# A change to a kernel

A Trainium2 kernel in Tile for eight cores. Each change is traced through the code before it is run; then its result is given, and at the end why.

## The inputs

From the reference program:

~~~python
kernel_name = 'mk_xattn_ffn_d2_seqx_r8_c8e7ea'
~~~

The reference program's inputs, by name, type and shape, before any split over the cores:

~~~text
x: bfloat16 [8, 128, 256]
ctx_2048: bfloat16 [8, 128, 256]
L0_xattn_ssm_kernel: bfloat16 [16, 256]
L0_xattn_D: bfloat16 [16]
L0_ffn_Wr: bfloat16 [256, 8]
L0_ffn_Wg: bfloat16 [8, 256, 256]
L0_ffn_Wu: bfloat16 [8, 256, 256]
L0_ffn_Wd: bfloat16 [8, 256, 256]
L1_xattn_theta_w: bfloat16 [64, 128]
L1_xattn_theta_b: bfloat16 [64]
L1_xattn_phi_w: bfloat16 [64, 128]
L1_xattn_phi_b: bfloat16 [64]
L1_xattn_g_w: bfloat16 [64, 128]
L1_xattn_g_b: bfloat16 [64]
L1_xattn_ln_gamma: bfloat16 [64, 256]
L1_xattn_ln_beta: bfloat16 [64, 256]
L1_xattn_out_w: bfloat16 [128, 64]
L1_xattn_out_b: bfloat16 [128]
L1_ffn_gate_w: bfloat16 [32, 256]
L1_ffn_w11: bfloat16 [32, 128, 256]
L1_ffn_w33: bfloat16 [32, 128, 256]
L1_ffn_w22: bfloat16 [32, 256, 128]
L1_ffn_sw1: bfloat16 [256, 256]
L1_ffn_sw2: bfloat16 [256, 256]
L1_ffn_sw3: bfloat16 [256, 256]
~~~

## The kernel

This version passes the check below.

~~~python
from concourse import mybir
import concourse.bass as bass
from concourse.kernels.custom_comms import mesh
A = mybir.ActivationFunctionType
O = mybir.AluOpType
X = mybir.AxisListType.X
BF = mybir.dt.bfloat16
HF = mybir.dt.float16
F32 = mybir.dt.float32
G = [list(range(8))]
S8 = ("core_a", "core_b", "hbm")
def input_shard_spec():
    r = {n: (S8, None, None) for n in ("x", "ctx_2048", "L1_ffn_w11", "L1_ffn_w33", "L1_ffn_w22")}
    for n in ("L1_ffn_sw1", "L1_ffn_sw3", "L1_ffn_sw2"):
        r[n] = (S8, None)
    return r
def kernel(tc, ins, outs):
    nc = tc.nc
    E = mybir.EngineType
    with tc.tile_pool(name="sb", bufs=1) as sb, tc.tile_pool(name="wk", bufs=2) as wk, tc.tile_pool(
        name="ps", bufs=2, space=bass.MemoryType.PSUM
    ) as ps, tc.tile_pool(name="acc", bufs=1, space=bass.MemoryType.PSUM) as accp, tc.tile_pool(
        name="dr", bufs=1, space=bass.MemoryType.DRAM
    ) as dr:
        wallA = sb.tile([128, 8, 4, 4, 128], BF, name="wallA")
        wallB = sb.tile([128, 8, 4, 256], BF, name="wallB")
        wallS = sb.tile([128, 8, 2, 96], BF, name="wallS")
        every = sb.tile([128, 8, 256], BF, name="every")
        with tc.collective(
            replica_groups=G, shared_outs=[wallA[:], wallB[:], wallS[:], every[:]], sems=7
        ) as co, tc.manual_schedule(engines={E.PE, E.Activation, E.Pool, E.DVE, E.SP}):
            body(tc, ins, outs, sb, wk, ps, accp, dr, wallA, wallB, wallS, every, co)
W1 = 4
W3 = (6, 2, 1, 1, 2, 2, 6, 6)
def body(tc, ins, outs, sb, wk, ps, accp, dr, wallA, wallB, wallS, every, co):
    nc = tc.nc
    V, S, P, T = nc.vector, nc.scalar, nc.gpsimd, nc.tensor
    ld = nc.sync.dma_start
    cnt = [0]
    def mtile(shape, dt, tag="m"):
        cnt[0] += 1
        return ps.tile(shape, dt, name=f"pm{cnt[0]}", tag=tag)
    def sbt(name, shape, dt):
        return sb.tile(shape, dt, name=name)
    ssm = ins["L0_xattn_ssm_kernel"]
    pad = dr.tile([2, 256], BF, name="pad")
    s_ap, p_ap = ssm[:, :], pad[:, :]
    ctx = sbt("ctx", [128, 256], BF)
    ld(ctx[:], ins["ctx_2048"][0])
    x0 = sbt("x0", [128, 256], BF)
    TT = sbt("TT", [128, 16, 256], BF)
    def loadTT(lo, hi):
        ld(TT[:, lo:hi, :], bass.AP(s_ap.tensor, s_ap.offset + lo * 256 - 127, [[1, 128], [256, hi - lo], [1, 256]]))
    loadTT(1, 4)
    ld(x0[:], ins["x"][0])
    ld(pad[:, :], ssm[0:1, :].to_broadcast([2, 256]))
    for k in (4, 8, 12):
        loadTT(k, k + 4)
    ld(TT[:, 0, :], bass.AP(p_ap.tensor, p_ap.offset + 129, [[1, 128], [1, 256]]))
    raw = {}
    for n in ("w11", "w33", "w22"):
        raw[n] = sbt("raw" + n, [128, 4 * 256], BF)
    def ownload(n):
        ld(raw[n][:].rearrange("p (e d) -> p e d", e=4), ins["L1_ffn_" + n].rearrange("e i d -> i e d"))
    ownload("w11")
    ownload("w33")
    wr = sbt("wr", [128, 2, 8], BF)
    ld(wr[:], ins["L0_ffn_Wr"].rearrange("(c p) e -> p c e", p=128))
    Wg, Wu, Wd = (sbt(n, [128, 8, 2, 256], BF) for n in ("Wg", "Wu", "Wd"))
    shst = sbt("shst", [128, 256], BF)
    thph = sbt("thph", [128, 128], BF)
    small = [(shst[k * 32 : k * 32 + 32, :], ins["L1_ffn_" + n][:, :]) for k, n in enumerate(("sw1", "sw3", "sw2", "gate_w"))]
    small += [(thph[k * 64 : k * 64 + 64, :], ins["L1_xattn_" + n][:, :]) for k, n in enumerate(("theta_w", "phi_w"))]
    gamma, beta = sbt("gamma", [128, 128], BF), sbt("beta", [128, 128], BF)
    for t, n in ((gamma, "L1_xattn_ln_gamma"), (beta, "L1_xattn_ln_beta")):
        for c in range(2):
            small.append((t[c * 64 : c * 64 + 64, :], ins[n][:, c * 128 : c * 128 + 128]))
    for half in range(2):
        for t, n in ((Wg, "L0_ffn_Wg"), (Wu, "L0_ffn_Wu"), (Wd, "L0_ffn_Wd")):
            ld(t[:, half * 4 : half * 4 + 4], ins[n][half * 4 : half * 4 + 4].rearrange("e (c p) i -> p e c i", p=128))
            for _ in range(2):
                if small:
                    ld(*small.pop(0))
    ld(
        raw["w22"][:].rearrange("p (e c i) -> p e c i", e=4, c=2),
        ins["L1_ffn_w22"].rearrange("e (c p) i -> p e c i", p=128),
    )
    ident = sbt("ident", [128, 128], BF)
    P.memset(ident[:], 1.0)
    P.affine_select(ident[:], ident[:], pattern=[[-1, 128]], compare_op=O.is_equal, fill=0.0, base=0, channel_multiplier=1)
    msk = sbt("msk", [128, 128], BF)
    P.memset(msk[:], 1.0)
    P.affine_select(msk[:], msk[:], pattern=[[1, 128]], compare_op=O.is_ge, fill=0.0, base=-127, channel_multiplier=1)
    Dc = sbt("Dc", [128, 1], BF)
    P.dma_start(Dc[:], ins["L0_xattn_D"][:].unsqueeze(1).to_broadcast([16, 8]))
    bd = sbt("bd", [128, 16, 8], BF)
    P.memset(bd[:], 1.0)
    P.affine_select(bd[:], bd[:], pattern=[[-8, 16], [0, 8]], compare_op=O.is_ge, fill=0.0, base=0, channel_multiplier=1)
    P.affine_select(bd[:], bd[:], pattern=[[8, 16], [0, 8]], compare_op=O.is_ge, fill=0.0, base=7, channel_multiplier=-1)
    mhalf = sbt("mhalf", [128, 1], F32)
    V.memset(mhalf[:], -0.5)
    fz = sbt("fz", [128, 512], BF)
    V.memset(fz[:], 0.5)
    onesr = sbt("onesr", [128, 256], BF)
    V.memset(onesr[:], 1.0)
    def warm(t, n):
        for _ in range(n):
            T.matmul(t[:], fz[:, 0:128], fz[:], start=True, stop=True, skip_group_check=True)
    onesF = sbt("onesF", [128, 128], F32)
    V.memset(onesF[:], 1.0 / 128.0)
    dmy = sbt("dmy", [128, 4], F32)
    S.activation(dmy[:, 0:1], mhalf[:], A.Silu)
    identh = sbt("identh", [128, 128], HF)
    V.tensor_copy(identh[:], ident[:])
    ident256 = sbt("ident256", [128, 128], BF)
    V.tensor_scalar(ident256[:], ident[:], 256.0, None, op0=O.mult)
    identF = sbt("identF", [128, 128], F32)
    V.tensor_copy(identF[:], ident[:])
    ident16 = sbt("ident16", [128, 128], BF)
    V.tensor_scalar(ident16[:], ident[:], 16.0, None, op0=O.mult)
    def lnstats(src, k):
        st = sbt(f"st{k}", [128, 6], F32)
        V.bn_stats(st[:], src)
        mv = sbt(f"mv{k}", [128, 2], F32)
        V.bn_aggr(mv[:], st[:])
        rs = sbt(f"rs{k}", [128, 1], F32)
        V.tensor_scalar(mv[:, 1:2], mv[:, 1:2], 1e-5, None, op0=O.add)
        P.tensor_tensor(rs[:], mv[:, 1:2], mhalf[:], op=O.pow)
        return mv, rs
    def center(src, mv, k):
        xc = sbt(f"xc{k}", [128, 256], HF)
        V.tensor_scalar(xc[:], src, mv[:, 0:1], None, op0=O.subtract)
        return xc
    def normT(xc, rs, k):
        dgr = sbt(f"dgr{k}", [128, 128], HF)
        V.tensor_scalar(dgr[:], identh[:], rs[:], None, op0=O.mult)
        d = [sbt(f"xnT{k}{c}", [128, 128], HF) for c in range(2)]
        for c in range(2):
            pt = mtile([128, 128], F32)
            T.matmul(pt[:], xc[:, c * 128 : (c + 1) * 128], dgr[:], start=True, stop=True)
            (V.tensor_copy if c == 0 else S.copy)(d[c][:], pt[:])
        return d
    def transpose2(src, name, copy):
        pt = mtile([128, 2, 128], HF)
        for c in range(2):
            T.transpose(pt[:, c, :], src[:, c * 128 : (c + 1) * 128], identh[:])
        d = sbt(name, [128, 2, 128], HF)
        copy(d[:], pt[:])
        return d
    wt = accp.tile([128, 512], F32, name="wt", tag="acc2")
    warm(wt, 3)
    crev = sbt("crev", [128, 2, 128], BF)
    V.tensor_copy(crev[:, 0, :], ctx[:, 127::-1])
    V.tensor_copy(crev[:, 1, :], ctx[:, 255:127:-1])
    ctp = mtile([128, 2, 128], F32)
    for c in range(2):
        T.matmul(ctp[:, c, :], crev[:, c, :], ident[:], start=True, stop=True)
    ctxT = sbt("ctxT", [128, 2, 128], HF)
    S.mul(ctxT[:], ctp[:], 0.25)
    q = sbt("q", [128, 256], HF)
    kv = [sbt(f"kv{c}", [128, 16, 8, 8], HF) for c in range(2)]
    def mkkv(e, c, hf):
        cc = ctxT[:, c, hf * 64 : hf * 64 + 64].rearrange("p (h i) -> p h i", i=8)
        e.tensor_tensor(
            kv[c][:, hf * 8 : hf * 8 + 8],
            cc.unsqueeze(3).to_broadcast([128, 8, 8, 8]),
            cc.unsqueeze(2).to_broadcast([128, 8, 8, 8]),
            op=O.mult,
        )
    def mask(e, k):
        lo = k * 4
        hi = k * 4 + 4
        e.tensor_tensor(
            TT[:, lo:hi, 0:128], TT[:, lo:hi, 0:128], msk[:].unsqueeze(1).to_broadcast([128, hi - lo, 128]), op=O.mult
        )
    mkkv(P, 1, 1)
    st0 = sbt("st0", [128, 6], F32)
    V.bn_stats(st0[:], x0[:])
    mkkv(V, 0, 0)
    mv0 = sbt("mv0", [128, 2], F32)
    V.bn_aggr(mv0[:], st0[:])
    V.tensor_scalar(mv0[:, 1:2], mv0[:, 1:2], 1e-5, 256.0, op0=O.add, op1=O.mult)
    rq = sbt("rq", [128, 1], F32)
    P.tensor_tensor(rq[:], mv0[:, 1:2], mhalf[:], op=O.pow)
    mkkv(V, 1, 0)
    bdD = sbt("bdD", [128, 128], BF)
    V.tensor_scalar(bdD[:], bd[:].rearrange("p a b -> p (a b)"), Dc[:], None, op0=O.mult)
    V.tensor_scalar(q[:], x0[:], mv0[:, 0:1], rq[:], op0=O.subtract, op1=O.mult)
    mkkv(P, 0, 1)
    for k in range(4):
        mask(V, k)
    wq = sbt("wq", [128, 256], HF)
    P.tensor_tensor(wq[:], ctx[:], q[:], op=O.mult)
    owz = sbt("owz", [128, 2, 128], BF)
    P.memset(owz[:], 0.0)
    gwn = sbt("gwn", [64, 128], BF)
    P.dma_start(gwn[:], ins["L1_xattn_g_w"][:, :])
    outw = sbt("outw", [128, 2, 64], BF)
    ow_ap = ins["L1_xattn_out_w"][:, :]
    P.dma_start(outw[:], bass.AP(ow_ap.tensor, ow_ap.offset, [[64, 128], [0, 2], [1, 64]]))
    sm = {}
    for n, r in (("theta_b", 64), ("phi_b", 64)):
        sm[n] = sbt(n, [r, 1], BF)
        P.dma_start(sm[n][:], ins["L1_xattn_" + n][:].unsqueeze(1))
    warm(wt, 6)
    qT = transpose2(q, "qT", S.copy)
    xr = accp.tile([128, 256], F32, name="xr", tag="acc")
    T.matmul(xr[:], ident[:], x0[:], start=True, stop=False, skip_group_check=True)
    prod = sbt("prod", [128, 2, 8, 16, 8], HF)
    for hf in range(2):
        for lc in range(2):
            yt = mtile([128, 8, 8, 8], F32, tag="g" if lc == 0 else "u")
            for h in (1, 2, 3, 4, 5, 6, 7, 0):
                hh = hf * 8 + h
                o = yt[:, h].rearrange("p i j -> p (i j)")
                r0 = kv[0][:, hh].rearrange("p i j -> p (i j)")
                r1 = kv[1][:, hh].rearrange("p i j -> p (i j)")
                if lc == 0:
                    T.matmul(o, TT[:, hh, 0:128], r0, start=True, stop=True)
                else:
                    T.matmul(o, TT[:, hh, 128:256], r0, start=True, stop=False)
                    T.matmul(o, TT[:, hh, 0:128], r1, start=False, stop=True)
            qv = qT[:, lc, hf * 64 : hf * 64 + 64].rearrange("p (h i) -> p h i", i=8)
            V.tensor_tensor(
                prod[:, lc, :, hf * 8 : hf * 8 + 8, :].rearrange("p i h j -> p h i j"),
                yt[:],
                qv.unsqueeze(3).to_broadcast([128, 8, 8, 8]),
                op=O.mult,
            )
    dps = mtile([128, 256], F32)
    T.matmul(dps[:], bdD[:], wq[:], start=True, stop=True)
    dsb = sbt("dsb", [128, 256], HF)
    S.copy(dsb[:], dps[:])
    dt_ = sbt("dt_", [128, 256], HF)
    P.tensor_tensor(dt_[:], dsb[:], ctx[:], op=O.mult)
    ownA = sbt("ownA", [128, 4, 4, 128], BF)
    ownB = sbt("ownB", [128, 4, 256], BF)
    def owntr(hf):
        pt = mtile([128, 2, 4, 128], BF)
        for k in range(2):
            for w in range(2):
                for dc in range(2):
                    o = (hf * 2 + k) * 256 + dc * 128
                    T.transpose(pt[:, k, w * 2 + dc, :], raw[("w11", "w33")[w]][:, o : o + 128], ident[:])
        S.copy(ownA[:, hf * 2 : hf * 2 + 2], pt[:])
    owntr(0)
    for lc in range(2):
        if lc == 1:
            T.matmul(xr[:], ident16[:], dt_[:], start=False, stop=False, skip_group_check=True)
        for i in range(8):
            T.matmul(
                xr[:, lc * 128 : lc * 128 + 128],
                prod[:, lc, i].rearrange("p h j -> p (h j)"),
                ident256[:],
                start=False,
                stop=(i == 7),
                skip_group_check=True,
            )
    mv1, rs1 = lnstats(xr[:], 1)
    outbr, gbr = sbt("outbr", [1, 128], BF), sbt("gbr", [1, 64], BF)
    P.dma_start(outbr[:], ins["L1_xattn_out_b"][:].unsqueeze(0))
    P.dma_start(gbr[:], ins["L1_xattn_g_b"][:].unsqueeze(0))
    xc1 = center(xr[:], mv1, 1)
    smp = mtile([128, 576], BF, tag="u")
    T.transpose(smp[:, 0:128], thph[:], ident[:])
    T.transpose(smp[:, 128:192], gwn[:], ident[:64, :64])
    T.transpose(smp[:, 192:320], outw[:].rearrange("p c l -> p (c l)"), ident[:])
    for dc in range(2):
        T.transpose(smp[:, 320 + dc * 128 : 448 + dc * 128], shst[:, dc * 128 : dc * 128 + 128], ident[:])
    smT = sbt("smT", [128, 192], BF)
    S.copy(smT[:], smp[:, 0:192])
    owntr(1)
    thp = mtile([64, 256], F32, tag="u")
    T.matmul(thp[:], smT[:, 0:64], ctx[:], start=True, stop=True)
    warm(wt, W1)
    xn1T = normT(xc1, rs1, 1)
    ownS = sbt("ownS", [128, 2, 96], BF)
    gaT = sbt("gaT", [128, 2, 32], BF)
    shv = smp[:, 320:576].rearrange("p (c f) -> p c f", c=2)
    S.copy(ownS[:], shv[:, :, 0:96])
    for c in range(2):
        S.copy(owz[c * 64 : c * 64 + 64, c, :], smp[c * 64 : c * 64 + 64, 192:320])
    theta = sbt("theta", [64, 256], HF)
    V.tensor_scalar(theta[:], thp[:], sm["theta_b"][:], None, op0=O.add)
    V.tensor_copy(gaT[:], shv[:, :, 96:128])
    def bcast(dst, src_, k, pat):
        co.remote_dma_broadcast_einops(dst, src_, remote_sem=co.sems[k], repeat=pat)
        co.wait_inc(co.sems[k], 16, acquire=[dst])
    def bcastA(k):
        bcast(wallA[:, :, 2 * k : 2 * k + 2], ownA[:, 2 * k : 2 * k + 2], k, "R p k a f -> S p R k a f")
    lp = mtile([128, 8], F32)
    for c in range(2):
        T.matmul(lp[:], xn1T[c][:], wr[:, c, :], start=(c == 0), stop=(c == 1))
    def up0(e2, mid=None):
        pts = []
        for W, tag in ((Wg, "g"), (Wu, "u")):
            pt = mtile([128, 2, 2, 128], F32, tag=tag)
            pts.append(pt)
            for e in range(2):
                for c in range(2):
                    for hc in range(2):
                        T.matmul(
                            pt[:, c, e, :],
                            W[:, e2 * 2 + e, hc, c * 128 : c * 128 + 128],
                            xn1T[hc][:],
                            start=(hc == 0),
                            stop=(hc == 1),
                        )
            if tag == "g" and mid:
                mid()
        return pts
    lg = lp
    m8 = sbt("m8", [128, 8], F32)
    V.max(m8[:], lg[:])
    nb = sbt("nb", [128, 1], F32)
    V.tensor_scalar(nb[:], m8[:, 0:1], m8[:, 1:2], -0.5, op0=O.add, op1=O.mult)
    th0 = sbt("th0", [128, 8], F32)
    S.activation(th0[:], lg[:], A.Tanh, bias=nb[:])
    sel = sbt("sel", [128, 8], F32)
    V.tensor_scalar(sel[:], lg[:], m8[:, 1:2], 0.5, op0=O.is_ge, op1=O.mult)
    c0 = sbt("c0", [128, 8], HF)
    V.scalar_tensor_tensor(c0[:], th0[:], 1.0, sel[:], op0=O.add, op1=O.mult)
    cb0 = sbt("cb0", [128, 8, 128], BF)
    fl = lambda t: t[:].rearrange("p c e t -> p c (e t)")
    def silu0(gp, up, evac):
        sg = wk.tile([128, 2, 2, 128], BF, name="sg", tag="sg")
        S.activation(sg[:], gp[:], A.Silu)
        if evac:
            us = wk.tile([128, 2, 2, 128], HF, name="us", tag="us")
            S.copy(us[:], up[:])
            up = us
        return sg, up
    def act0c(sg):
        V.tensor_scalar(sg[:], sg[:], 7.0, -7.0, op0=O.min, op1=O.max)
    def act0m(su):
        hu = wk.tile([128, 2, 2, 128], BF, name="hu", tag="hu")
        V.tensor_tensor(hu[:], su[0][:], su[1][:], op=O.mult)
        return hu
    def act0b(hu, e2, eng):
        cbv = cb0[:, e2 * 2 : e2 * 2 + 2, :].rearrange("p e t -> p (e t)").unsqueeze(1).to_broadcast([128, 2, 256])
        hc_ = sbt(f"hc_{e2}", [128, 2, 2, 128], BF)
        eng.tensor_tensor(fl(hc_), fl(hu), cbv, op=O.mult)
        return hc_
    def down0(e2, hc_):
        for e in range(2):
            for c in range(2):
                T.matmul(
                    xr[:],
                    hc_[:, c, e, :],
                    Wd[:, e2 * 2 + e, c, :],
                    start=False,
                    stop=(e2 == 3 and e == 1 and c == 1),
                    skip_group_check=True,
                )
    def cbc0(qd):
        cp = mtile([128, 4, 128], F32)
        for e in range(4):
            T.matmul(cp[:, e, :], c0[:, qd * 4 + e : qd * 4 + e + 1].to_broadcast([128, 128]), ident[:], start=True, stop=True)
        cps.append(cp)
    cps = []
    def cbe(qd):
        V.tensor_copy(cb0[:, qd * 4 : qd * 4 + 4, :], cps[qd][:])
    p0 = up0(0)
    sg0 = silu0(*p0, True)
    p1 = up0(1)
    cbc0(0)
    cbc0(1)
    sg1 = silu0(*p1, True)
    act0c(sg0[0])
    cbe(0)
    h0 = act0b(act0m(sg0), 0, V)
    p2 = up0(2)
    act0c(sg1[0])
    m1 = act0m(sg1)
    h1 = act0b(m1, 1, P)
    bcast(wallS[:], ownS[:], 3, "R p a f -> S p R a f")
    bcastA(0)
    bcastA(1)
    sg2 = silu0(*p2, True)
    p3 = up0(3)
    cbe(1)
    act0c(sg2[0])
    h2 = act0b(act0m(sg2), 2, P)
    sg3 = silu0(*p3, False)
    S.activation(dmy[:, 1:2], mhalf[:], A.Exp)
    act0c(sg3[0])
    h3 = act0b(act0m(sg3), 3, V)
    for e2, h_ in enumerate((h0, h1, h2, h3)):
        down0(e2, h_)
    mv2, rs2 = lnstats(xr[:], 2)
    xc2 = center(xr[:], mv2, 2)
    pt = mtile([128, 4, 256], BF, tag="u")
    for k in range(4):
        for c in range(2):
            o = k * 256 + c * 128
            T.transpose(pt[:, k, c * 128 : c * 128 + 128], raw["w22"][:, o : o + 128], ident[:])
    S.copy(ownB[:], pt[:])
    bcast(wallB[:], ownB[:], 2, "R p a f -> S p R a f")
    pgT = sbt("pgT", [128, 128], HF)
    V.tensor_scalar(pgT[:], smT[:, 64:192], rs2[:], None, op0=O.mult)
    wt2 = mtile([128, 512], F32)
    warm(wt2, W3[0])
    php = mtile([64, 256], F32)
    T.matmul(php[:], pgT[:, 0:64], xc2[:], start=True, stop=True)
    warm(wt2, W3[1])
    phi = sbt("phi", [64, 256], HF)
    V.tensor_scalar(phi[:], php[:], sm["phi_b"][:], None, op0=O.add)
    scp = mtile([128, 2, 256], F32, tag="g")
    for c in range(2):
        T.matmul(scp[:, c, :], theta[:, c * 128 : c * 128 + 128], phi[:], start=True, stop=True)
    gxp = mtile([128, 2, 64], F32)
    for c in range(2):
        T.matmul(gxp[:, c, :], xc2[:, c * 128 : c * 128 + 128], pgT[:, 64:128], start=True, stop=False)
        T.matmul(gxp[:, c, :], onesr[0:1, 0:128], gbr[:], start=False, stop=True)
    gx = sbt("gx", [128, 2, 65], HF)
    P.memset(gx[:, :, 64:65], 1.0)
    S.copy(gx[:, :, 0:64], gxp[:])
    stp = mtile([128, 2, 256], F32, tag="u")
    for sc in range(2):
        T.matmul(stp[:, sc, :], phi[:, sc * 128 : sc * 128 + 128], theta[:], start=(sc == 0), stop=False, skip_group_check=True)
    wt3 = accp.tile([128, 512], F32, name="wt3", tag="acc2")
    warm(wt3, W3[2])
    s13 = sbt("s13", [128, 2, 2, 256], BF)
    for wi in range(2):
        P.tensor_copy(
            s13[:, wi].rearrange("p a (r f) -> p r a f", f=32), wallS[:, :, :, wi * 32 : wi * 32 + 32]
        )
    nmx = sbt("nmx", [128, 2], BF)
    V.tensor_reduce(nmx[:], scp[:], axis=X, op=O.max, negate=True)
    pT = sbt("pT", [128, 2, 256], BF)
    for sc in range(2):
        for c in range(2):
            T.matmul(
                stp[:, sc, c * 128 : c * 128 + 128],
                nmx[:, c : c + 1].to_broadcast([128, 128]),
                ident[:],
                start=False,
                stop=True,
                skip_group_check=True,
            )
    S.activation(pT[:], stp[:], A.Exp)
    T.matmul(xr[:], ident[:], ctx[:], start=False, stop=False, skip_group_check=True)
    T.matmul(xr[:], outbr[:], onesr[0:1, :], start=False, stop=False, skip_group_check=True)
    warm(wt3, W3[3])
    ttps = []
    for c in range(2):
        ttp = mtile([128, 65], F32)
        for sc in range(2):
            T.matmul(ttp[:], pT[:, sc, c * 128 : c * 128 + 128], gx[:, sc, :], start=(sc == 0), stop=(sc == 1))
        ttps.append(ttp)
    rsm = sbt("rsm", [128, 2], F32)
    for c in (1, 0):
        V.reciprocal(rsm[:, c : c + 1], ttps[c][:, 64:65])
    tt = sbt("tt", [128, 2, 64], HF)
    S.mul(tt[:, 1, :], ttps[1][:, 0:64], rsm[:, 1:2])
    V.tensor_scalar(tt[:, 0, :], ttps[0][:, 0:64], rsm[:, 0:1], None, op0=O.mult)
    S.activation(dmy[:, 2:3], mhalf[:], A.Silu)
    warm(wt3, W3[4])
    ttf = tt[:].rearrange("p c l -> p (c l)")
    st = sbt("lst", [128, 6], F32)
    V.bn_stats(st[:], ttf)
    sq = sbt("sq", [128, 2], F32)
    V.bn_aggr(sq[:], st[:])
    V.scalar_tensor_tensor(sq[:, 1:2], sq[:, 0:1], sq[:, 0:1], sq[:, 1:2], op0=O.mult, op1=O.add)
    warm(wt3, W3[5])
    mmp = mtile([128, 2], F32)
    T.matmul(mmp[:], onesF[:], sq[:], start=True, stop=True)
    tx = mtile([128, 128], HF)
    T.transpose(tx[:], ttf, identh[:])
    warm(wt3, W3[6])
    ngm = sbt("ngm", [128, 1], F32)
    V.tensor_scalar(ngm[:], mmp[:, 0:1], -1.0, None, op0=O.mult)
    vv = sbt("vv", [128, 1], F32)
    e2 = sbt("e2", [128, 1], F32)
    V.tensor_scalar(e2[:], mmp[:, 1:2], 1e-5, None, op0=O.add)
    V.scalar_tensor_tensor(vv[:], mmp[:, 0:1], ngm[:], e2[:], op0=O.mult, op1=O.add)
    lrs = sbt("lrs", [128, 1], F32)
    P.tensor_tensor(lrs[:], vv[:], mhalf[:], op=O.pow)
    z = sbt("z", [128, 128], F32)
    V.scalar_tensor_tensor(z[:], tx[:], ngm[:], gamma[:], op0=O.add, op1=O.mult)
    z2 = sbt("z2", [128, 128], F32)
    V.scalar_tensor_tensor(z2[:], z[:], lrs[:], beta[:], op0=O.mult, op1=O.add)
    hr = sbt("hr", [128, 128], BF)
    V.tensor_scalar(hr[:], z2[:], 0.0, None, op0=O.max)
    for c in range(2):
        T.matmul(xr[:, c * 128 : c * 128 + 128], owz[:, c, :], hr[:], start=False, stop=True, skip_group_check=True)
    mv3, rs3 = lnstats(xr[:], 3)
    xc3 = center(xr[:], mv3, 3)
    warm(wt3, W3[7])
    xn3T = normT(xc3, rs3, 3)
    gtp = mtile([128, 32], F32)
    for c in range(2):
        T.matmul(gtp[:], xn3T[c][:], gaT[:, c, :], start=(c == 0), stop=(c == 1))
    gp = mtile([128, 4, 128], F32, tag="g")
    up = mtile([128, 4, 128], F32, tag="u")
    for wi, pt in ((0, gp), (1, up)):
        for e in range(2):
            for dc in range(2):
                T.matmul(
                    pt[:, e, :], s13[:, wi, dc, e * 128 : e * 128 + 128], xn3T[dc][:], start=(dc == 0), stop=(dc == 1)
                )
    th1 = sbt("th1", [128, 32], F32)
    S.activation(th1[:], gtp[:], A.Tanh, scale=0.5)
    gm = sbt("gm", [128, 8], F32)
    gv = gtp[:].rearrange("p (g k) -> p g k", k=4)
    V.tensor_reduce(gm[:], gv, axis=X, op=O.max)
    gs = sbt("gs", [128, 8], F32)
    V.max(gs[:], gm[:])
    sig = sbt("sig", [128, 32], F32)
    V.tensor_scalar(sig[:], th1[:], 0.5, 0.50000006, op0=O.mult, op1=O.add)
    pen = sbt("pen", [128, 8], F32)
    V.tensor_scalar(pen[:], gm[:], gs[:, 3:4], -1e30, op0=O.is_lt, op1=O.mult)
    ml = sbt("ml", [128, 32], F32)
    V.tensor_tensor(
        ml[:].rearrange("p (g k) -> p g k", k=4), gv, pen[:].unsqueeze(2).to_broadcast([128, 8, 4]), op=O.add
    )
    sgs = sbt("sgs", [128, 2, 128], BF)
    S.activation(sgs[:], gp[:, 0:2, :], A.Silu)
    t8 = sbt("t8", [128, 8], F32)
    V.max(t8[:], ml[:])
    ws = sbt("ws", [128, 32], BF)
    wsum = sbt("wsum", [128, 1], F32)
    rk = lambda t: t[:].rearrange("p (r k) -> p r k", k=4)
    V.scalar_tensor_tensor(
        ws[:].rearrange("p (k r) -> p r k", r=8), rk(ml), t8[:, 5:6], rk(sig), op0=O.is_ge, op1=O.mult, accum_out=wsum[:]
    )
    hsh = sbt("hsh", [128, 2, 128], BF)
    V.tensor_tensor(hsh[:], sgs[:], up[:, 0:2, :], op=O.mult)
    y1 = accp.tile([128, 256], F32, name="y1", tag="acc2")
    hh = []
    def up1(gi):
        k, r0 = gi // 2, (gi % 2) * 4
        gp = mtile([128, 4, 128], F32, tag="g")
        up = mtile([128, 4, 128], F32, tag="u")
        for wi, pt in ((0, gp), (2, up)):
            for e in range(4):
                for dc in range(2):
                    T.matmul(pt[:, e, :], wallA[:, r0 + e, k, wi + dc, :], xn3T[dc][:], start=(dc == 0), stop=(dc == 1))
        return gp, up
    def silu1(gp):
        sg = wk.tile([128, 4, 128], BF, name="sg4", tag="sg4")
        S.activation(sg[:], gp[:], A.Silu)
        return sg
    def mul1(gi, sg, up):
        hu = sbt(f"hu4_{gi}", [128, 4, 128], BF)
        V.tensor_tensor(hu[:], sg[:], up[:], op=O.mult)
        return hu
    def cmul1(gi, hu):
        hc_ = sbt(f"hc4_{gi}", [128, 4, 128], BF)
        V.tensor_tensor(hc_[:], hu[:], cb[:, gi * 4 : gi * 4 + 4, :], op=O.mult)
        hh.append(hc_)
    def down1(gi):
        k, r0 = gi // 2, (gi % 2) * 4
        for e in range(4):
            T.matmul(y1[:], hh[gi][:, e, :], wallB[:, r0 + e, k, :], start=(gi == 0 and e == 0), stop=(gi == 7 and e == 3))
    pp = up1(0)
    sgc = silu1(pp[0])
    hus = []
    cd = dr.tile([32, 128], BF, name="cd")
    c1T = sbt("c1T", [32, 128], BF)
    cb = sbt("cb", [128, 32, 128], BF)
    for gi in range(8):
        nx = up1(gi + 1) if gi < 7 else None
        if gi == 0:
            ctp1 = mtile([32, 128], BF)
            T.transpose(ctp1[:], ws[:], ident[:])
            S.copy(c1T[:], ctp1[:])
            ld(cd[:, :], c1T[:])
            cda = cd[:, :]
            for h in range(4):
                ld(cb[:, h * 8 : h * 8 + 8, :], bass.AP(cda.tensor, cda.offset + h * 1024, [[0, 128], [128, 8], [1, 128]]))
        hus.append(mul1(gi, sgc, pp[1]))
        if gi == 0:
            rw = sbt("rw", [128, 1], F32)
            V.reciprocal(rw[:], wsum[:])
            V.tensor_scalar(rw[:], rw[:], 2.5, None, op0=O.mult)
        if gi >= 5:
            cmul1(gi - 5, hus[gi - 5])
        if nx:
            sgc = silu1(nx[0])
        pp = nx
    for c in range(2):
        T.matmul(xr[:], hsh[:, c, :], wallS[:, :, c, 64:96], start=False, stop=(c == 1), skip_group_check=True)
    x3s = sbt("x3s", [128, 256], F32)
    S.copy(x3s[:], xr[:])
    for gi in range(8):
        if gi >= 3:
            cmul1(gi, hus[gi])
        down1(gi)
    x4 = sbt("x4", [128, 256], BF)
    V.scalar_tensor_tensor(x4[:], y1[:], rw[:], x3s[:], op0=O.mult, op1=O.add)
    cuts = ((0, 32), (32, 80), (80, 128))
    for h, (a, b) in enumerate(cuts):
        bcast(every[a:b], x4[a:b, :], 4 + h, "R p f -> S p R f")
    ov = outs[0].rearrange("b p l -> p b l")
    for a, b in cuts:
        ld(ov[a:b], every[a:b])
~~~

## The check

Each version is built for the chip and then run in the instruction-level simulator with its race detector on. The run must end, and the outputs must be finite and agree with the reference within bounds. A version can fail by a data race, a semaphore race, a deadlock, NaN or inf, wrong values, a read of memory that it has not written, or a refusal by the build. The simulator fills memory that was never written with NaN and refuses most reads of bytes that still belong to an earlier tile. Tile gives a tile its slot at its first write; tiles of one tag take their slots in the order in which the code first writes them, while other ready work may be reordered; a deadlock over slots is found when the kernel is built. The race detector takes semaphore waits and drains, with what follows from them, as order. Queue order serves between TensorE's matmuls and transposes, except in the row-tile case below; on another engine it does not order a compute instruction's write after an earlier compute instruction's read, whatever the distance. It also counts as data races, when nothing orders them, two engines on one PSUM bank and 32-partition quadrant, reads included; two matmuls from different row tiles of one tiling mode into one bank and quadrant; and two Pool instructions in which different Q7 cores both read or both write the same 16 partitions, the cores being counted from each operand's start partition. A wait on an engine's compute instruction covers its earlier compute instructions. Most reads of SBUF or PSUM bytes last written under another tensor's name are refused, padding included.

## Change 1, to the kernel above

~~~diff
--- before.py
+++ after.py
@@ -48,15 +48,16 @@
     ctx = sbt("ctx", [128, 256], BF)
     ld(ctx[:], ins["ctx_2048"][0])
     x0 = sbt("x0", [128, 256], BF)
+    ld(pad[:, :], ssm[0:1, :].to_broadcast([2, 256]))
     TT = sbt("TT", [128, 16, 256], BF)
     def loadTT(lo, hi):
         ld(TT[:, lo:hi, :], bass.AP(s_ap.tensor, s_ap.offset + lo * 256 - 127, [[1, 128], [256, hi - lo], [1, 256]]))
     loadTT(1, 4)
     ld(x0[:], ins["x"][0])
-    ld(pad[:, :], ssm[0:1, :].to_broadcast([2, 256]))
-    for k in (4, 8, 12):
-        loadTT(k, k + 4)
+    loadTT(4, 8)
     ld(TT[:, 0, :], bass.AP(p_ap.tensor, p_ap.offset + 129, [[1, 128], [1, 256]]))
+    loadTT(8, 12)
+    loadTT(12, 16)
     raw = {}
     for n in ("w11", "w33", "w22"):
         raw[n] = sbt("raw" + n, [128, 4 * 256], BF)
@@ -167,28 +168,26 @@
             cc.unsqueeze(2).to_broadcast([128, 8, 8, 8]),
             op=O.mult,
         )
-    def mask(e, k):
-        lo = k * 4
-        hi = k * 4 + 4
+    def mask(e, lo, hi):
         e.tensor_tensor(
             TT[:, lo:hi, 0:128], TT[:, lo:hi, 0:128], msk[:].unsqueeze(1).to_broadcast([128, hi - lo, 128]), op=O.mult
         )
-    mkkv(P, 1, 1)
+    mkkv(V, 0, 0)
     st0 = sbt("st0", [128, 6], F32)
     V.bn_stats(st0[:], x0[:])
-    mkkv(V, 0, 0)
     mv0 = sbt("mv0", [128, 2], F32)
     V.bn_aggr(mv0[:], st0[:])
     V.tensor_scalar(mv0[:, 1:2], mv0[:, 1:2], 1e-5, 256.0, op0=O.add, op1=O.mult)
     rq = sbt("rq", [128, 1], F32)
     P.tensor_tensor(rq[:], mv0[:, 1:2], mhalf[:], op=O.pow)
+    mkkv(P, 0, 1)
     mkkv(V, 1, 0)
+    V.tensor_scalar(q[:], x0[:], mv0[:, 0:1], rq[:], op0=O.subtract, op1=O.mult)
+    mkkv(P, 1, 1)
+    for a, b in ((1, 4), (4, 8), (0, 1), (8, 12), (12, 16)):
+        mask(V, a, b)
     bdD = sbt("bdD", [128, 128], BF)
     V.tensor_scalar(bdD[:], bd[:].rearrange("p a b -> p (a b)"), Dc[:], None, op0=O.mult)
-    V.tensor_scalar(q[:], x0[:], mv0[:, 0:1], rq[:], op0=O.subtract, op1=O.mult)
-    mkkv(P, 0, 1)
-    for k in range(4):
-        mask(V, k)
     wq = sbt("wq", [128, 256], HF)
     P.tensor_tensor(wq[:], ctx[:], q[:], op=O.mult)
     owz = sbt("owz", [128, 2, 128], BF)
@@ -206,7 +205,7 @@
     qT = transpose2(q, "qT", S.copy)
     xr = accp.tile([128, 256], F32, name="xr", tag="acc")
     T.matmul(xr[:], ident[:], x0[:], start=True, stop=False, skip_group_check=True)
-    prod = sbt("prod", [128, 2, 8, 16, 8], HF)
+    prod = sbt("prod", [128, 2, 16, 8, 8], HF)
     for hf in range(2):
         for lc in range(2):
             yt = mtile([128, 8, 8, 8], F32, tag="g" if lc == 0 else "u")
@@ -221,11 +220,12 @@
                     T.matmul(o, TT[:, hh, 128:256], r0, start=True, stop=False)
                     T.matmul(o, TT[:, hh, 0:128], r1, start=False, stop=True)
             qv = qT[:, lc, hf * 64 : hf * 64 + 64].rearrange("p (h i) -> p h i", i=8)
+            if lc == 1:
+                ye = sbt(f"ye{hf}", [128, 8, 8, 8], HF)
+                S.copy(ye[:], yt[:])
+                yt = ye
             V.tensor_tensor(
-                prod[:, lc, :, hf * 8 : hf * 8 + 8, :].rearrange("p i h j -> p h i j"),
-                yt[:],
-                qv.unsqueeze(3).to_broadcast([128, 8, 8, 8]),
-                op=O.mult,
+                prod[:, lc, hf * 8 : hf * 8 + 8], yt[:], qv.unsqueeze(2).to_broadcast([128, 8, 8, 8]), op=O.mult
             )
     dps = mtile([128, 256], F32)
     T.matmul(dps[:], bdD[:], wq[:], start=True, stop=True)
@@ -250,7 +250,7 @@
         for i in range(8):
             T.matmul(
                 xr[:, lc * 128 : lc * 128 + 128],
-                prod[:, lc, i].rearrange("p h j -> p (h j)"),
+                prod[:, lc].rearrange("p h j i -> p (h j) i")[:, :, i],
                 ident256[:],
                 start=False,
                 stop=(i == 7),
@@ -261,28 +261,9 @@
     P.dma_start(outbr[:], ins["L1_xattn_out_b"][:].unsqueeze(0))
     P.dma_start(gbr[:], ins["L1_xattn_g_b"][:].unsqueeze(0))
     xc1 = center(xr[:], mv1, 1)
-    smp = mtile([128, 576], BF, tag="u")
-    T.transpose(smp[:, 0:128], thph[:], ident[:])
-    T.transpose(smp[:, 128:192], gwn[:], ident[:64, :64])
-    T.transpose(smp[:, 192:320], outw[:].rearrange("p c l -> p (c l)"), ident[:])
-    for dc in range(2):
-        T.transpose(smp[:, 320 + dc * 128 : 448 + dc * 128], shst[:, dc * 128 : dc * 128 + 128], ident[:])
-    smT = sbt("smT", [128, 192], BF)
-    S.copy(smT[:], smp[:, 0:192])
     owntr(1)
-    thp = mtile([64, 256], F32, tag="u")
-    T.matmul(thp[:], smT[:, 0:64], ctx[:], start=True, stop=True)
     warm(wt, W1)
     xn1T = normT(xc1, rs1, 1)
-    ownS = sbt("ownS", [128, 2, 96], BF)
-    gaT = sbt("gaT", [128, 2, 32], BF)
-    shv = smp[:, 320:576].rearrange("p (c f) -> p c f", c=2)
-    S.copy(ownS[:], shv[:, :, 0:96])
-    for c in range(2):
-        S.copy(owz[c * 64 : c * 64 + 64, c, :], smp[c * 64 : c * 64 + 64, 192:320])
-    theta = sbt("theta", [64, 256], HF)
-    V.tensor_scalar(theta[:], thp[:], sm["theta_b"][:], None, op0=O.add)
-    V.tensor_copy(gaT[:], shv[:, :, 96:128])
     def bcast(dst, src_, k, pat):
         co.remote_dma_broadcast_einops(dst, src_, remote_sem=co.sems[k], repeat=pat)
         co.wait_inc(co.sems[k], 16, acquire=[dst])
@@ -373,20 +354,42 @@
     act0c(sg1[0])
     m1 = act0m(sg1)
     h1 = act0b(m1, 1, P)
-    bcast(wallS[:], ownS[:], 3, "R p a f -> S p R a f")
-    bcastA(0)
-    bcastA(1)
     sg2 = silu0(*p2, True)
     p3 = up0(3)
     cbe(1)
     act0c(sg2[0])
     h2 = act0b(act0m(sg2), 2, P)
+    shp = mtile([128, 2, 128], BF)
+    for dc in range(2):
+        T.transpose(shp[:, dc, :], shst[:, dc * 128 : dc * 128 + 128], ident[:])
+    smp = mtile([128, 320], BF)
+    T.transpose(smp[:, 0:128], thph[:], ident[:])
+    T.transpose(smp[:, 128:192], gwn[:], ident[:64, :64])
+    T.transpose(smp[:, 192:320], outw[:].rearrange("p c l -> p (c l)"), ident[:])
+    ownS = sbt("ownS", [128, 2, 96], BF)
+    gaT = sbt("gaT", [128, 2, 32], BF)
     sg3 = silu0(*p3, False)
+    S.copy(ownS[:], shp[:, :, 0:96])
+    bcast(wallS[:], ownS[:], 3, "R p a f -> S p R a f")
+    bcastA(0)
+    bcastA(1)
+    smT = sbt("smT", [128, 192], BF)
+    S.copy(smT[:], smp[:, 0:192])
     S.activation(dmy[:, 1:2], mhalf[:], A.Exp)
     act0c(sg3[0])
-    h3 = act0b(act0m(sg3), 3, V)
-    for e2, h_ in enumerate((h0, h1, h2, h3)):
-        down0(e2, h_)
+    m3 = act0m(sg3)
+    h3 = act0b(m3, 3, V)
+    down0(0, h0)
+    down0(1, h1)
+    thp = mtile([64, 256], F32)
+    T.matmul(thp[:], smT[:, 0:64], ctx[:], start=True, stop=True)
+    down0(2, h2)
+    down0(3, h3)
+    theta = sbt("theta", [64, 256], HF)
+    S.activation(theta[:], thp[:], A.Identity, bias=sm["theta_b"][:])
+    S.copy(gaT[:], shp[:, :, 96:128])
+    for c in range(2):
+        S.copy(owz[c * 64 : c * 64 + 64, c, :], smp[c * 64 : c * 64 + 64, 192:320])
     mv2, rs2 = lnstats(xr[:], 2)
     xc2 = center(xr[:], mv2, 2)
     pt = mtile([128, 4, 256], BF, tag="u")
~~~

### Trace

**Step 1. The hunks in order.**
- Loads: the `pad` load moves ahead of `loadTT(1, 4)`, and the loop becomes `loadTT(4, 8)`, the `TT[:, 0]` load, `loadTT(8, 12)`, `loadTT(12, 16)`. Buffers: DRAM `pad`, SBUF `TT`.
- `mask(e, lo, hi)` takes bounds. The `mkkv` calls change order, and `bdD` and `q` move. Buffers: `kv`, `TT`, `q`, `bdD`.
- `prod` becomes `[128, 2, 16, 8, 8]`.
- For `lc == 1` the PSUM tile `yt` is copied to a new SBUF tile `ye{hf}`, and the q broadcast moves from axis 3 to axis 2.
- The matmul on `prod` takes a strided slice.
- The block of `smp`, `smT`, `thp`, `ownS`, `gaT`, `owz` and `theta` leaves the place before `normT`.
- It returns after `h2`, split into `shp` and `smp` plus a later `thp`, all on tag "m" where `smp` and `thp` were on "u". `theta` moves from VectorE to ScalarE, and the three broadcasts move later.

**Step 2. Loads.** Does any slice of `TT` go unwritten? The loads cover 1..3, 4..7, 0, 8..11 and 12..15, which is all 16. The read of `pad` starts at 129 and reaches 129+127+255 = 511, the last of 2·256 elements. Tile orders it behind the `pad` load through the tile's access history. Closed.

**Step 3. Masks.** The ranges are (1,4), (4,8), (0,1), (8,12), (12,16). Each slice is multiplied once, and `hi - lo` gives 3, 4, 1, 4, 4 in the broadcast. The order follows the loads. Closed.

**Step 4. kv and q.** `mkkv` runs for (0,0), (0,1), (1,0), (1,1), so all four quarters are written. `q` still needs `rq` from Pool, whose `pow` stands before `mkkv(P, 0, 1)`. `bdD` precedes its use in `dps`. No wait runs backwards here.

**Step 5. prod indices: do the values survive the swap?** Before: prod[i,h,j] = y[h,i,j]·q[h,i]. Now `qv.unsqueeze(2)` gives prod[h,a,b] = y[h,a,b]·q[h,b], and the matmul takes b = i as its slice, so column (h, a) sums y[h,a,i]·q[h,i].

The two agree only if y is symmetric in its last two indices. `kv` is cc[h,i]·cc[h,j], from `cc.unsqueeze(3)` times `cc.unsqueeze(2)`, which is symmetric. `TT[:, hh]` does not depend on i or j. So y is symmetric and the sum is the same.

For i = 0, 3 and 7 the slice starts at element 0, 3 and 7 with step 8 over 128 columns. (h j) merges because 64 = 8·8. The operand stays 128 by 128 fp16 in SBUF.

**Step 6. `ye`.** ScalarE reads PSUM and writes fp16 SBUF. The VectorE multiply then has two SBUF inputs, both starting at partition 0. The names `ye0` and `ye1` are distinct, and growth is 2·1024 bytes. The fp16 copy rounds y before the product; `prod` was fp16 already, and the 0.25 on `ctxT` keeps y at a sixteenth. Overflow looks unlikely, though the drawn inputs are not printed.

**Step 7. Broadcasts.** `ownS` is written by `S.copy(ownS[:], shp[:, :, 0:96])` before `bcast(wallS...)`. `ownA` halves come from `owntr(0)` and `owntr(1)`, both earlier. Each semaphore index 3, 0, 1 is still used once. Nothing is lost with the removed block.

**Step 8. The slots of tag "m": how many live tiles are asked for?** Pool `ps` has `bufs=2` per tag, one bank each, so "m" has two slots. The first writes on "m" from the router on are:
- `lp`: say slot A.
- `cps[0]`: slot B.
- `cps[1]`: slot A, once `m8`, `th0` and `sel` have read `lp`.
- `shp`: slot B, once `cbe(0)` has read `cps[0]`; that line stands earlier.
- `smp`: slot A, once `cbe(1)` has read `cps[1]`; also earlier.
- `thp`: needs A or B back.

Which readers still hold A and B when `thp` is first written? `shp` is read by `S.copy(ownS[:], ...)`, before `thp`, and by `S.copy(gaT[:], shp[:, :, 96:128])`, after it. `smp` is read by `S.copy(smT[:], ...)`, before, and by the two `S.copy(owz[...], smp[..., 192:320])`, after. So neither tile is finished: three tiles of one tag are live over two slots.

**Step 9. Can one of the late readers run first?** The ScalarE lines in code order are:

`S.activation(theta[:], thp[:], A.Identity, bias=sm["theta_b"][:])`
`S.copy(gaT[:], shp[:, :, 96:128])`
`S.copy(owz[...], smp[...])` twice.

`theta` reads `thp`, so it waits for `T.matmul(thp[:], smT[:, 0:64], ctx[:])`. That matmul waits for a slot, which waits for `gaT` (slot B) or both `owz` copies (slot A). These stand behind `theta` on the same engine. The cycle is thp matmul → gaT or owz → theta → thp matmul.

A scheduler free to reorder could lift the `gaT` copy, whose input is ready, over `theta` and break the cycle. The kernel opens `tc.manual_schedule(engines={E.PE, E.Activation, E.Pool, E.DVE, E.SP})`, which names Activation. The natural reading is that code order is kept on it. How strictly it is kept is not printed, and the Trainium skill does not say; this is the remaining doubt.

**Step 10. Did the earlier placement have the same shape?** There `smp` and `thp` were two tiles on "u" with two slots. `thp` took the second slot while `smp` was still held, and the late readers of `smp` came before the next "u" tile in `up0(0)`. Splitting off `shp` adds the third tile. Moving `theta` ahead of `gaT` and `owz` on a single engine closes the ring, since the old `theta` and `gaT` ran on VectorE.

**Step 11. Remaining places.** The TensorE lines `down0(2, h2)` and `down0(3, h3)` stand behind the `thp` matmul, so `xr`, `mv2` and all that follows would wait as well. The bf16 `[64, 1]` bias of the new activation is a per-partition SBUF pointer, a form the Trainium skill's activation-table page allows, though it names no dtype for it. The `shp` and `smp` transposes keep bf16 in and out and fit a bank (512 and 640 bytes). `owz` is zeroed on Pool long before its copies.

**Step 12. Weighing.** Loads, masks, `prod` symmetry and broadcasts close. The open fault is the slot cycle on tag "m": `thp` needs a slot that only ScalarE instructions queued behind its own reader can free. With Activation in manual order it does not depend on timing, and the build should find it. The forecast is a deadlock at build, with a pass left only if the scheduler may lift the `gaT` copy over `theta`.

Verdict before the run: it deadlocks (chance of passing: 17 in 100).

### Result

The version deadlocked.

~~~text
concourse.bass_interp.DeadlockException: Deadlock detected!
Tile pm25_541 (needed by I-542, InstMatmult from kernel.py::385) is waiting for a slot of tag 'm' of pool 'ps' (bufs=2); all of that tag's slots are held by pm23_507, pm24_510.
If the tiles on a line above must be live at the same time, raise bufs= for their tag or give some of them another tag.
Core 0, ins I-543, InstMatmult from kernel.py::328 deadlocked waiting for instruction I-542, InstMatmult from kernel.py::385 to start in instruction I-543
Core 0, ins I-544, InstMatmult from kernel.py::328 deadlocked waiting for instruction I-543, InstMatmult from kernel.py::328 to start in instruction I-544
Core 0, ins I-545, InstMatmult from kernel.py::328 deadlocked waiting for instruction I-544, InstMatmult from kernel.py::328 to start in instruction I-545
Core 0, ins I-552, InstActivation from kernel.py::389 deadlocked waiting for instruction I-542, InstMatmult from kernel.py::385 to complete in instruction I-552
Core 0, ins I-553, InstTensorCopy from kernel.py::390 deadlocked waiting for instruction I-552, InstActivation from concourse/kernel
~~~

## Trying a fix

Step 9 found this ring. pm25_541 is thp, written by I-542 (line 385); pm23_507 and pm24_510 are shp and smp. Activation I-552 (389) is theta, and copy I-553 (390), behind it, is gaT. Reading gaT before theta frees the slot of shp.

~~~diff
--- before.py
+++ after.py
@@ -376,4 +376,5 @@
     smT = sbt("smT", [128, 192], BF)
     S.copy(smT[:], smp[:, 0:192])
+    S.copy(gaT[:], shp[:, :, 96:128])
     S.activation(dmy[:, 1:2], mhalf[:], A.Exp)
     act0c(sg3[0])
@@ -388,5 +389,4 @@
     theta = sbt("theta", [64, 256], HF)
     S.activation(theta[:], thp[:], A.Identity, bias=sm["theta_b"][:])
-    S.copy(gaT[:], shp[:, :, 96:128])
     for c in range(2):
         S.copy(owz[c * 64 : c * 64 + 64, c, :], smp[c * 64 : c * 64 + 64, 192:320])
~~~

Both reads of shp now precede thp, so thp takes its slot while smp keeps the other: two live tiles over two slots. wt2 then follows theta and php follows the owz copies, neither in a ring. No memory is added. What remains is a fault hidden so far, in the Identity activation with its bf16 bias, the strided prod operand or the fp16 ye copy; none looks likely. Chance of passing: 85 in 100.

The patched version passed the check.

The patched version passes, which confirms that freeing the slot of `shp` before `thp` opens the ring; it was not run on a chip. The patch cures the fault and gives up only the late place of the `gaT` copy, which now stands ahead of the `Exp` activation and `theta`. By the code, moving both `owz` copies ahead of `theta` instead would free the slot of `smp`; no run tested that.

## Why change 1 failed

A tag has `bufs` slots, and when all of them are held, a new tile of it waits until every read and write of one of the holders is done; the message states the slot count and the holders. Under `tc.manual_schedule` with Activation listed, a later copy is held behind an earlier activation. Before the change `smp` and `thp` were the only two of these tiles, on tag "u", and the `owz` copies stood ahead of `theta`, which ran on VectorE.

On a chip. The build stops while the instructions are being ordered, so no program exists and nothing reaches a chip.

The trace in hindsight. One sentence of step 1 is false, without weight for the verdict: it puts the whole moved block before `normT`, but `ownS`, `gaT`, the `owz` copies and `theta` stood after it. The last sentence of step 10 is partly false: `theta` was not moved ahead of `gaT`, for it already stood ahead of it, both on VectorE. What the change did there was to put `theta` ahead of the `owz` copies and all of them on ScalarE. Steps 8 and 9 decided it, and both hold. Step 9 rested partly on a guess, "The natural reading is that code order is kept on it"; the message's wait of the copy on the activation in front of it settles that doubt. Step 11's claim that the `down0` matmuls behind `thp` would wait is borne out by the message. The trace named no second fault, and none showed. The changes it closed, such as the `prod` layout and the broadcasts, are untouched in the patched version, which passed.

To carry over. When a change moves tiles onto a shared tag or moves their readers within or between engines under a manual schedule, count the live tiles against `bufs` at each first write. Where all slots are held, check that at least one holder has no remaining read or write that waits, through data, slots, engine order or otherwise, for the new tile; one such holder is enough, as the patched version shows, in which the `owz` copies still stand behind `theta`.
